# A change to a kernel

A Trainium2 kernel in raw Bass. Each change is traced through the code before it is run; then its result is given, and at the end why.

## The inputs

The reference program's inputs, by name, type and shape:

~~~text
x: float32 [2, 256, 64, 64]
L0_conv_gn_gamma: float32 [256]
L0_conv_gn_beta: float32 [256]
L0_conv_w_qkv: float32 [768, 256]
L0_conv_w_proj: float32 [256, 256]
L0_conv_b_proj: float32 [256]
L1_conv_W: float32 [256, 4]
L1_conv_b: float32 [256]
L2_conv_w1: float32 [64, 256]
L2_conv_bn1_g: float32 [64]
L2_conv_bn1_b: float32 [64]
L2_conv_bn1_m: float32 [64]
L2_conv_bn1_v: float32 [64]
L2_conv_woff: float32 [27, 64, 3, 3]
L2_conv_boff: float32 [27]
L2_conv_w2: float32 [64, 64, 3, 3]
L2_conv_dcn_b: float32 [64]
L2_conv_bn2_g: float32 [64]
L2_conv_bn2_b: float32 [64]
L2_conv_bn2_m: float32 [64]
L2_conv_bn2_v: float32 [64]
L2_conv_w3: float32 [256, 64]
L2_conv_bn3_g: float32 [256]
L2_conv_bn3_b: float32 [256]
L2_conv_bn3_m: float32 [256]
L2_conv_bn3_v: float32 [256]
L3_conv_gn1_g: float32 [256]
L3_conv_gn1_b: float32 [256]
L3_conv_dw1: float32 [256, 1, 7, 7]
L3_conv_pw1: float32 [18, 256, 1, 1]
L3_conv_pwb1: float32 [18]
L3_conv_w1: float32 [256, 256, 3, 3]
L3_conv_b1: float32 [256]
L3_conv_gn2_g: float32 [256]
L3_conv_gn2_b: float32 [256]
L3_conv_dw2: float32 [256, 1, 7, 7]
L3_conv_pw2: float32 [18, 256, 1, 1]
L3_conv_pwb2: float32 [18]
L3_conv_w2: float32 [256, 256, 3, 3]
L3_conv_b2: float32 [256]
~~~

## The kernel

This version passes the check below. Parts that the changes do not touch are left out, as marked.

~~~python
from contextlib import ExitStack
import numpy as np
import concourse.bass as bass
from concourse import mybir
F32, F16, I32 = mybir.dt.float32, mybir.dt.float16, mybir.dt.int32
ALU = mybir.AluOpType
ACT = mybir.ActivationFunctionType
AX = mybir.AxisListType
B, C, H, W = 2, 256, 64, 64
PIX = H * W
CH = C // 128
NT = PIX // 128
# ... lines 13 to 15 left out
CHUNK = 512
NCH = PIX // CHUNK
TY = H + 2
KK = 9
# ... lines 20 to 29 left out
GN0_G, GN0_B, BN3_G, BN3_B, BN3_M, BN3_V, GN1_G, GN1_B, B1, GN2_G, GN2_B, B2 = range(12)
BN1_G, BN1_B, BN1_M, BN1_V, DCN_B, BN2_G, BN2_B, BN2_M, BN2_V = range(9)
def program(nc, x, wqkv, wproj, pos_l, pos_r, vec, vec64, w1, woff, boff, w2, w3, dw, pw, pwb, wd,
            ident, mean32, mean8, sel2, sel3, base2, base3, out):
    ctx = ExitStack()
    with ctx:
        def sb(name, shape, dt=F32):
            return ctx.enter_context(nc.sbuf_tensor(name, shape, dt))
        def sem(name):
            return ctx.enter_context(nc.semaphore(name))
        table64 = nc.dram_tensor("corners64", (TY * TY, 4 * CB), F32, kind="Internal").ap()
        table256 = nc.dram_tensor("corners256", (TY * TY, 4 * C), F32, kind="Internal").ap()
        X = sb("X", [128, CH, PIX])
# ... lines 43 to 60 left out
        bnst = sb("bnst", [128, CH, 8, 6])
# ... lines 62 to 70 left out
        bn3b = sb("bn3b", [128, CH])
# ... lines 72 to 76 left out
        class Carver:
            def __init__(self, start=0):
                self.at = start
            def f32(self, *dims, parts=128, dt=F32):
                n = int(np.prod(dims))
                words = n if dt != F16 else n // 2
                view = arena[0:parts, self.at:self.at + words]
# ... lines 84 to 107 left out
        POSL = [att.f32(2, C, parts=38) for _ in range(2)]
        bot = Carver()
        HP2 = bot.f32(PW2 * PW2, parts=CB)
        STG2 = [bot.f32(CHUNK, parts=CB) for _ in range(2)]
        TS2 = [bot.f32(4, CB) for _ in range(2)]
        T2 = [bot.f32(CHUNK, parts=3 * O2) for _ in range(2)]
# ... lines 114 to 120 left out
        IDX2 = bot.f32(NT + 5, KK, dt=I32)
        IS2 = bot.f32(4, KK, dt=I32)
# ... lines 123 to 125 left out
        H2 = [bot.f32(128, parts=CB) for _ in range(2)]
        dcn = Carver()
        OUT = dcn.f32(CH, PIX)
        hole = dcn.at
        HP7 = dcn.f32(CH, PW7 * PW7)
        after = dcn.at
# ... lines 132 to 134 left out
        T3 = [dcn.f32(CHUNK, parts=7 * O3) for _ in range(2)]
# ... lines 136 to 138 left out
        TAPS = NCH * KK
# ... lines 140 to 152 left out
        ZERO = Carver().f32(4 * C)
        ps = ctx.enter_context(nc.psum_tensor("ps", [128, 8, CHUNK], F32))
        psf = ps[:, :, :].rearrange("p a b -> p (a b)")
        loaded = sem("loaded")
        dve_step = sem("dve_step")
        act_step = sem("act_step")
        pool_step = sem("pool_step")
        zeroed = sem("zeroed")
        base_loaded = sem("base_loaded")
# ... lines 162 to 167 stand in the diff
        aol_free = sem("aol_free")
        unit_ready = sem("unit_ready")
        unit_copied = sem("unit_copied")
        key_cast = sem("key_cast")
        query_cast = sem("query_cast")
        mx_ready = sem("mx_ready")
        mx_done = sem("mx_done")
        mstat_ready = sem("mstat_ready")
        aux_ready = sem("aux_ready")
# ... lines 177 to 207 left out
        is_ready = sem("is_ready")
# ... lines 209 to 213 left out
        e_free = sem("e_free")
# ... lines 215 to 229 left out
        arrived = sem("arrived")
        go_act = sem("go_act")
        go_dve = sem("go_dve")
        go_pe = sem("go_pe")
        go_pool = sem("go_pool")
# ... lines 235 to 241 left out
        def chunk(n):
            return bass.ds(n * CHUNK, CHUNK)
# ... lines 244 to 259 left out
        for g in range(STEPS // 2):
            if rows_in(g) is not None:
                aux.append(("rows", rows_in(g)))
            if sums_in(g) is not None:
# ... lines 264 to 269 left out
        def _(sp):
            def load_x(b):
                for i in range(4):
                    at = slice(i * PIX // 4, (i + 1) * PIX // 4)
                    sp.dma_start(X[:, :, at], x[bass.ds(b, 1), :, at].rearrange("o (a p) n -> p (o a) n", p=128)).then_inc(x_part[i], 16)
# ... lines 275 to 279 left out
            for dst, src in first_loads:
                sp.dma_start(dst, src).then_inc(norm_loaded, 16)
# ... lines 282 to 287 left out
            sp.sem_inc(go_act, 1)
            sp.sem_inc(go_dve, 1)
            sp.sem_inc(go_pe, 1)
            sp.sem_inc(go_pool, 1)
            for dst, src in loads:
                sp.dma_start(dst, src).then_inc(loaded, 16)
# ... lines 294 to 306 left out
            def table_writes(p, n, stage, table, cc):
# ... lines 308 to 310 left out
                for dy in range(2):
                    for dx in range(2):
                        for r in range(2):
                            dst = rows[bass.ds(8 * n + r + 1 - dy, 4, 2), 1 - dx:1 - dx + W, 2 * dy + dx, :]
                            sp.dma_start(dst.rearrange("y x c -> x y c"),
                                             stage[r * W:(r + 1) * W, :, :]).then_inc(ts_free[p], 16)
            for b in range(B):
# ... lines 318 to 325 left out
                sp.sem_inc(go_act, 1)
                sp.sem_inc(go_dve, 1)
                sp.sem_inc(go_pe, 1)
                sp.sem_inc(go_pool, 1)
# ... lines 330 to 334 left out
                with sp.Fori(0, NCH // 2) as n2:
                    for p in range(2):
# ... lines 337 to 339 left out
                        for q in range(2):
                            sp.dma_start(POSL[p][32 * q:32 * q + 6], pos_l[:, bass.ds(2 * n, 2), :]).then_inc(aol_ready[p], 16)
# ... lines 342 to 361 left out
                sp.sem_inc(go_act, 1)
                sp.sem_inc(go_dve, 1)
                sp.sem_inc(go_pe, 1)
                sp.sem_inc(go_pool, 1)
# ... lines 366 to 369 left out
                sp.sem_inc(go_act, 1)
                sp.sem_inc(go_dve, 1)
                sp.sem_inc(go_pe, 1)
                sp.sem_inc(go_pool, 1)
                with sp.Fori(0, NCH // 2) as n2:
# ... lines 375 to 381 left out
                sp.sem_inc(go_act, 1)
                sp.sem_inc(go_dve, 1)
                sp.sem_inc(go_pe, 1)
                sp.sem_inc(go_pool, 1)
# ... lines 386 to 388 left out
                sp.sem_inc(go_act, 1)
                sp.sem_inc(go_dve, 1)
                sp.sem_inc(go_pe, 1)
                sp.sem_inc(go_pool, 1)
                with sp.Fori(0, NT) as t:
                    sp.wait_ge(weighted, 1)
                    sp.sem_inc(weighted, -1)
                    sp.sem_inc(pr_ready, 1)
                    sp.sem_inc(g2_free, 1)
                sp.sem_inc(pr_ready, 1)
                sp.drain().then_inc(arrived, 1)
                sp.wait_ge(arrived, 5)
                sp.sem_inc(arrived, -5)
                sp.sem_inc(go_act, 1)
# ... lines 403 to 415 stand in the diff
                    sp.drain().then_inc(arrived, 1)
                    sp.wait_ge(arrived, 5)
                    sp.sem_inc(arrived, -5)
                    sp.sem_inc(go_act, 1)
                    sp.sem_inc(go_dve, 1)
                    sp.sem_inc(go_pe, 1)
                    sp.sem_inc(go_pool, 1)
                    with sp.Fori(0, NCH // 2) as n2:
# ... lines 424 to 430 left out
                    sp.sem_inc(go_act, 1)
                    sp.sem_inc(go_dve, 1)
                    sp.sem_inc(go_pe, 1)
                    sp.sem_inc(go_pool, 1)
# ... lines 435 to 439 left out
                    sp.sem_inc(go_act, 1)
                    sp.sem_inc(go_dve, 1)
                    sp.sem_inc(go_pe, 1)
                    sp.sem_inc(go_pool, 1)
                    def samples_done():
                        sp.wait_ge(half_done, 1)
                        sp.sem_inc(half_done, -1)
                        sp.sem_inc(acc_free, 1)
                        sp.sem_inc(samp_ready, 1)
                        sp.sem_inc(g_free, 2)
                    def group_done(g):
                        for oh in range(CH):
# ... lines 452 to 457 stand in the diff
                    with sp.Fori(0, 2 * KK) as i:
                        samples_done()
                    with sp.Fori(1, NCH) as g:
                        with sp.Fori(0, 4) as i:
                            samples_done()
                        group_done(g - 1)
                        with sp.Fori(4, 2 * KK) as i:
                            samples_done()
                    sp.sem_inc(samp_ready, 2)
                    group_done(NCH - 1)
                    if layer == 1:
                        sp.wait_ge(fo_sent, 16 * NCH * CH)
                        sp.sem_inc(fo_sent, -16 * NCH * CH)
# ... lines 471 to 473 left out
                    sp.sem_inc(go_act, 1)
                    sp.sem_inc(go_dve, 1)
                    sp.sem_inc(go_pe, 1)
                    sp.sem_inc(go_pool, 1)
        @block.gpsimd
        def _(pool):
# ... lines 480 to 490 left out
            pool.wait_ge(go_pool, 1)
            pool.sem_inc(go_pool, -1)
# ... lines 493 to 499 left out
            for b in range(B):
# ... lines 501 to 510 left out
                pool.wait_ge(go_pool, 1)
                pool.sem_inc(go_pool, -1)
# ... lines 513 to 527 left out
                for n in range(STEPS):
# ... lines 529 to 532 left out
                    if kc == 1:
                        pool.tensor_tensor(SUMS[u % 2][:, 0, :], P[(n - 1) % 4][:, 0, :], P[n % 4][:, 0, :],
                                           ALU.add).then_inc(sum_a, 2)
                    elif kc > 1:
                        pool.wait_ge(sum_a, n)
                        pool.tensor_tensor(SUMS[u % 2][:, 0, :], SUMS[u % 2][:, 0, :], P[n % 4][:, 0, :],
                                           ALU.add).then_inc(sum_a, 1)
# ... lines 540 to 545 left out
                pool.wait_ge(go_pool, 1)
                pool.sem_inc(go_pool, -1)
# ... lines 548 to 550 left out
                pool.memset(IDX2[:, NT:NT + 5, :], 0).then_inc(pool_step, 1)
# ... lines 552 to 554 left out
                pool.wait_ge(go_pool, 1)
                pool.sem_inc(go_pool, -1)
                pool.drain().then_inc(arrived, 1)
                pool.wait_ge(go_pool, 1)
                pool.sem_inc(go_pool, -1)
                pool.drain().then_inc(arrived, 1)
                pool.wait_ge(go_pool, 1)
                pool.sem_inc(go_pool, -1)
                with pool.Fori(0, NT // 4) as t4:
                    for q in range(4):
                        p = q % 2
                        pool.wait_ge(is_ready, 1)
                        pool.sem_inc(is_ready, -1)
                        pool.wait_ge(g2_free, 1)
                        pool.sem_inc(g2_free, -1)
                        for k in range(KK):
                            pool.indirect_dma_start(G2[p][:, k, :], None, table64,
# ... lines 572 to 580 stand in the diff
                for layer in range(2):
                    pool.memset(HP7.rearrange("p a n -> p (a n)"), 0.0).then_inc(pool_step, 1)
                    pool.wait_ge(pool_step, 1)
                    pool.sem_inc(pool_step, -1)
                    pool.memset(IDX3[:, TAPS * 4:], 0).then_inc(pool_step, 1)
                    pool.wait_ge(pool_step, 1)
                    pool.sem_inc(pool_step, -1)
                    pool.memset(W4_3[:, TAPS * 16:], 0.0).then_inc(pool_step, 1)
                    pool.wait_ge(pool_step, 1)
# ... lines 590 to 592 left out
                    pool.wait_ge(go_pool, 1)
                    pool.sem_inc(go_pool, -1)
                    pool.drain().then_inc(arrived, 1)
                    pool.wait_ge(go_pool, 1)
                    pool.sem_inc(go_pool, -1)
                    pool.drain().then_inc(arrived, 1)
                    pool.wait_ge(go_pool, 1)
                    pool.sem_inc(go_pool, -1)
                    with pool.Fori(0, TAPS // 3) as i:
                        for k in range(3):
                            pool.wait_ge(is_ready, 1)
                            pool.sem_inc(is_ready, -1)
                            for t in range(4):
# ... lines 606 to 608 left out
                                pool.indirect_dma_start(
                                    G3[4 * k + t].rearrange("p a c -> p (a c)"), None, table256,
                                    bass.IndirectOffsetOnAxis(ap=IS3[:, k, t:t + 1], axis=0)).then_inc(g_ready[k][t // 2], 16)
                    pool.wait_ge(is_ready, 3)
                    pool.sem_inc(is_ready, -3)
                    pool.drain().then_inc(arrived, 1)
                    pool.wait_ge(go_pool, 1)
                    pool.sem_inc(go_pool, -1)
        @block.tensor
        def _(pe):
            mm, tr = nc.tensor.matmul, nc.tensor.transpose
            pe.drain().then_inc(arrived, 1)
            pe.wait_ge(go_pe, 1)
            pe.sem_inc(go_pe, -1)
# ... lines 623 to 627 left out
            def offset_conv(table, img, halves, pw_, ksize, wts, tbuf, no, sel, written_out=False):
                ko = ksize * no
                n = 4 * pw_
                def rows(blk, p):
                    pe.wait_ge(image_ready, 1)
                    pe.sem_inc(image_ready, -1)
                    for j in range(2):
                        first = True
                        for half in range(halves):
                            for ky in range(ksize):
                                last = mm(ps[0:ko, 2 + 2 * p + j, 0:n], wts(half, ky),
                                          img(half)[:, bass.ds((8 * blk + 4 * j + ky) * pw_, n)],
# ... lines 640 to 659 left out
                if written_out:
                    for n2 in range(NCH // 2 - 2):
                        two(n2)
                else:
                    with pe.Fori(0, NCH // 2 - 2) as n2:
                        two(n2)
                for p in range(2):
                    table(NCH - 2 + p, p)
                    rows(NCH - 3 + p, 1 - p)
                    shifted(p)
                rows(NCH - 1, 1)
                shifted(0)
                shifted(1)
            for b in range(B):
                gn_means(mean32_s)
                pe.drain().then_inc(arrived, 1)
                pe.wait_ge(go_pe, 1)
                pe.sem_inc(go_pe, -1)
                def unit(i):
# ... lines 679 to 681 left out
                    if kind == "v":
                        for k in range(2):
                            t = 2 * c + k
                            for half in range(CH):
                                last = mm(ps[:, i % 4, k * C:(k + 1) * C], X[:, half, t * 128:(t + 1) * 128],
                                          wqkv_s[:, half, 2 * C:3 * C], start=(half == 0), stop=(half == CH - 1))
                    else:
                        at = "qk".index(kind) * C + pair * 128
                        for half in range(CH):
                            last = mm(ps[:, i % 4, :], wqkv_s[:, half, at:at + 128],
                                      X[:, half, c * CHUNK:(c + 1) * CHUNK], start=(half == 0), stop=(half == CH - 1))
# ... lines 693 to 758 left out
                for g in range(STEPS // 2):
# ... lines 760 to 765 left out
                    if rows_in(g) is not None:
# ... lines 767 to 770 left out
                    if sums_in(g) is not None:
# ... lines 772 to 776 left out
                for n2 in range(NCH // 2):
                    for p in range(2):
# ... lines 779 to 783 left out
                        for oh in range(CH):
                            for half in range(CH):
                                mm(ps[:, 2 * p + oh, :], wproj_s[:, half, oh * 128:(oh + 1) * 128],
                                   QF[half][:, chunk(2 * n2 + p)], start=(half == 0), stop=False)
                        for k in range(2):
                            for oh in range(CH):
                                group = slice(32 * oh, 32 * oh + 6)
                                last = mm(ps[:, 2 * p + oh, k * C:(k + 1) * C], POSL[p][group, k, oh * 128:(oh + 1) * 128],
                                          pos_r_s[group, :], start=False, stop=(k == 1), tile_position=(32 * oh, 0))
                        last.then_inc(proj_ready, 2)
                pe.drain().then_inc(arrived, 1)
                pe.wait_ge(go_pe, 1)
                pe.sem_inc(go_pe, -1)
                pe.drain().then_inc(arrived, 1)
                pe.wait_ge(go_pe, 1)
                pe.sem_inc(go_pe, -1)
                def conv1(n):
                    pe.wait_ge(h1_free, 2)
                    pe.sem_inc(h1_free, -2)
                    for half in range(CH):
                        for q in range(2):
                            last = mm(ps[q * CB:(q + 1) * CB, 0, :], w1_s[:, half, :], X[:, half, chunk(n + q)],
                                      start=(half == 0), stop=(half == CH - 1), tile_position=(0, q * CB))
                    last.then_inc(h1_ready, 2)
                def table2(n, p):
# ... lines 809 to 816 left out
                    if p == 1 and n < NCH - 1:
# ... lines 818 to 822 left out
                pe.wait_ge(go_pe, 1)
                pe.sem_inc(go_pe, -1)
                pe.drain().then_inc(arrived, 1)
                pe.wait_ge(go_pe, 1)
                pe.sem_inc(go_pe, -1)
# ... lines 828 to 837 left out
                def mixed(p):
# ... lines 839 to 847 left out
                    pe.wait_ge(e_free, 1)
                    pe.sem_inc(e_free, -1)
                    for oh in range(CH):
                        last = mm(ps[:, 3 + p, oh * 128:(oh + 1) * 128], w3_s[:, oh * 128:(oh + 1) * 128],
                                  H2[p], start=True, stop=True)
                    last.then_inc(e_ready, 1)
                summed(0)
                with pe.Fori(0, NT // 2) as t2:
                    for p in range(2):
                        summed(1 - p)
                        mixed(p)
                pe.wait_ge(smt_ready, 2)
                pe.sem_inc(smt_ready, -2)
# ... lines 861 to 869 stand in the diff
                    pe.wait_ge(go_pe, 1)
                    pe.sem_inc(go_pe, -1)
                    def table3(n, p):
                        pe.wait_ge(stage_ready, 2)
                        pe.sem_inc(stage_ready, -2)
                        pe.wait_ge(tp_free, 1)
                        pe.sem_inc(tp_free, -1)
                        for t in range(4):
                            for half in range(CH):
# ... lines 879 to 884 left out
                    pe.wait_ge(go_pe, 1)
                    pe.sem_inc(go_pe, -1)
                    pe.drain().then_inc(arrived, 1)
                    pe.wait_ge(go_pe, 1)
                    pe.sem_inc(go_pe, -1)
# ... lines 890 to 898 left out
                    def tap(k):
# ... lines 900 to 902 left out
                        for oh in range(CH):
                            for half in range(CH):
                                last = mm(ps[:, 6 + oh, :],
                                          WD[:, k, half, oh * 128:(oh + 1) * 128], ST[k % 3][:, half, :],
# ... lines 907 to 912 left out
                    with pe.Fori(0, NCH) as g:
# ... lines 914 to 919 left out
                    pe.wait_ge(go_pe, 1)
                    pe.sem_inc(go_pe, -1)
        @block.scalar
        def _(act):
            af = nc.scalar.activation
            act.drain().then_inc(arrived, 1)
            act.wait_ge(go_act, 1)
            act.sem_inc(go_act, -1)
            def normed_chunks(norm):
                norm(0, 0)
                norm(1, 1)
                with act.Fori(0, NCH // 2 - 1) as n2:
# ... lines 932 to 934 left out
            for b in range(B):
                act.wait_ge(scalar_in, 1)
                act.sem_inc(scalar_in, -1)
                af(X[:, 1, :], X[:, 1, :], ACT.Identity, scale=gsc[:, 1:2], bias=gbi[:, 1:2]).then_inc(act_step, 1)
                act.wait_ge(act_step, 1)
                act.sem_inc(act_step, -1)
                act.drain().then_inc(arrived, 1)
                act.wait_ge(go_act, 1)
                act.sem_inc(go_act, -1)
                def row_copy(i):
                    act.wait_ge(aux_ready, aux_at[("rows", i)] + 1)
                    af(MROW[i // 4 % 2][:, i % 4 * 128:(i % 4 + 1) * 128], ps[:, 7, 0:128], ACT.Copy,
                       scale=1.0 / (HALF_SCALE ** 2 * ROW_COEF)).then_inc(aux_done, 1)
                def sums_copy(u):
# ... lines 949 to 951 left out
                    af(RC, ps[:, 7, :], ACT.Copy).then_inc(aux_done, 1)
                def weights(n):
# ... lines 954 to 958 left out
                    af(P[n % 4].rearrange("p h q -> p (h q)"),
                       ps[:, 2 * (n % 2):2 * (n % 2) + 2, :].rearrange("p h q -> p (h q)"),
                       ACT.Exp, scale=float(D) ** -0.5).then_inc(p_ready, 1)
                def raw_output(u):
# ... lines 963 to 965 left out
                    af(ORAW[u % 2], ps[:, 6, :], ACT.Copy).then_inc(o_done, 1)
                def unit_copy(i):
# ... lines 968 to 973 left out
                    af(to, ps[:, i % 4, :], ACT.Copy).then_inc(unit_copied, 1)
# ... lines 975 to 981 left out
                for g in range(STEPS // 2):
                    weights(2 * g)
                    weights(2 * g + 1)
                    if rows_in(g) is not None:
                        row_copy(rows_in(g))
                    if sums_in(g) is not None:
# ... lines 988 to 993 left out
                act.wait_ge(go_act, 1)
                act.sem_inc(go_act, -1)
                act.drain().then_inc(arrived, 1)
                act.wait_ge(go_act, 1)
                act.sem_inc(go_act, -1)
                def norm2(n, p):
# ... lines 1000 to 1004 left out
                    af(STG2[p], ps[half, 0, :], ACT.Relu, scale=bnf1[half, 0:1], bias=bnf1[half, 1:2]).then_inc(stage_ready, 1)
                    af(HP2.rearrange("p (y x) -> p y x", y=PW2)[:, bass.ds(8 * n + 1, 8), 1:1 + W],
                            ps[half, 0, :].rearrange("p (y x) -> p y x", x=W), ACT.Relu,
                            scale=bnf1[half, 0:1], bias=bnf1[half, 1:2]).then_inc(act_step, 1)
                    act.wait_ge(act_step, 1)
                    act.sem_inc(act_step, -1)
# ... lines 1011 to 1015 left out
                act.wait_ge(go_act, 1)
                act.sem_inc(go_act, -1)
                af(MASK2, OFF2[:, :, O3:O2], ACT.Sigmoid).then_inc(mask_ready, 1)
                act.drain().then_inc(arrived, 1)
                act.wait_ge(go_act, 1)
                act.sem_inc(go_act, -1)
                def staged2(t, q):
                    p = q % 2
                    act.wait_ge(smt_ps, 1)
                    act.sem_inc(smt_ps, -1)
                    act.sem_inc(pr_free, 1)
                    af(SMT2[p][:, 0:4, :].rearrange("p a b -> p (a b)"), ps[:, 6 * p, :],
# ... lines 1028 to 1048 stand in the diff
                for layer in range(2):
                    src = X[:, :, :] if layer == 0 else OUT
                    act.drain().then_inc(arrived, 1)
                    act.wait_ge(go_act, 1)
                    act.sem_inc(go_act, -1)
                    def norm3(n, p):
                        act.wait_ge(stage_free, 1)
                        act.sem_inc(stage_free, -1)
                        for half in range(CH):
                            af(STG3[p][:, half, :], src[:, half, chunk(n)], ACT.Relu,
                                   scale=gsc[:, half:half + 1], bias=gbi[:, half:half + 1]).then_inc(stage_ready, 1)
                        for half in range(CH):
                            padded = HP7[:, half, :].rearrange("p (y x) -> p y x", y=PW7)
                            af(padded[:, bass.ds(8 * n + 3, 8), 3:3 + W],
                                   src[:, half, chunk(n)].rearrange("p (y x) -> p y x", x=W), ACT.Relu,
                                   scale=gsc[:, half:half + 1], bias=gbi[:, half:half + 1]).then_inc(act_step, 1)
                        act.wait_ge(act_step, 2)
                        act.sem_inc(act_step, -2)
# ... lines 1067 to 1070 left out
                    act.wait_ge(go_act, 1)
                    act.sem_inc(go_act, -1)
                    act.drain().then_inc(arrived, 1)
                    act.wait_ge(go_act, 1)
                    act.sem_inc(go_act, -1)
                    def weights(j, k):
                        af(WS3[:, k, :], W4_3[:, bass.ds(j * 16, 16)], ACT.Copy).then_inc(act_step, 1)
                    def products(i, k):
                        act.wait_ge(act_step, 1)
                        act.sem_inc(act_step, -1)
                        for h in range(2):
                            act.wait_ge(acc_free, 1)
                            act.sem_inc(acc_free, -1)
                            act.wait_ge(g_ready[k][h], (i + 1 + (2 * b + layer) * (TAPS // 3)) * 32)
                            act.sem_inc(gathers_seen, 1)
                            for t in (2 * h, 2 * h + 1):
                                af(ps[:, h, (t % 2) * C:(t % 2 + 1) * C], G3[4 * k + t][:, 0, :], ACT.Copy,
                                       scale=WS3[:, k, 4 * t:4 * t + 1]).then_inc(prod_ready, 1)
                        weights(3 * i + k + 1, (k + 1) % 3)
                        af(IS3[:, k, :], IDX3[:, bass.ds((3 * i + k + 3) * 4, 4)], ACT.Copy).then_inc(is_ready, 1)
                    def staged(k):
# ... lines 1092 to 1095 left out
                        for half in range(CH):
                            af(ST[k][:, half, :], ps[:, 2 + half, :], ACT.Copy).then_inc(st_ready, 1)
                    def output(g):
                        for oh in range(CH):
                            act.wait_ge(o_ready, 1)
                            act.sem_inc(o_ready, -1)
                            if oh == CH - 1:
                                act.sem_inc(st_free, 1)
                            af(OUT[:, oh, chunk(g)], ps[:, 6 + oh, :], ACT.Identity,
                                    bias=vec_s[:, B1, oh:oh + 1]).then_inc(evicted, 1)
                    def three(i, begins=False, evict=None):
                        for k in range(3):
                            products(i, k)
                            if k > 0 or not begins:
                                staged((k - 1) % 3)
                            if k == 1 and evict is not None and layer == 0:
                                output(evict)
                    weights(0, 0)
                    af(IS3.rearrange("p a t -> p (a t)"), IDX3[:, 0:12], ACT.Copy).then_inc(is_ready, 3)
                    three(0, begins=True)
                    with act.Fori(1, 3) as k3:
                        three(k3)
                    with act.Fori(1, NCH) as g:
                        three(3 * g, evict=g - 1)
                        with act.Fori(1, 3) as k3:
                            three(3 * g + k3)
                    staged(2)
                    if layer == 0:
                        output(NCH - 1)
                    act.wait_ge(act_step, 1)
                    act.sem_inc(act_step, -1)
# ... lines 1127 to 1129 left out
                    act.wait_ge(go_act, 1)
                    act.sem_inc(go_act, -1)
        @block.vector
        def _(dve):
# ... lines 1134 to 1142 left out
            dve.sem_inc(e_free, 2)
# ... lines 1144 to 1150 left out
            dve.wait_ge(go_dve, 1)
            dve.sem_inc(go_dve, -1)
            def fold(sc, bi, g, bb, m, var, extra=None):
                v.tensor_scalar(sc, var, EPS, None, ALU.add).then_inc(dve_step, 1)
# ... lines 1155 to 1162 left out
                if extra is None:
# ... lines 1164 to 1169 left out
                else:
# ... lines 1171 to 1173 left out
                    v.tensor_tensor(bi, bi, sc, ALU.mult).then_inc(dve_step, 1)
                    dve.wait_ge(dve_step, 1)
                    dve.sem_inc(dve_step, -1)
                    v.tensor_tensor(bi, bi, bb, ALU.add).then_inc(dve_step, 1)
                    dve.wait_ge(dve_step, 1)
                    dve.sem_inc(dve_step, -1)
            def col(i):
                return vec64_s[:, i:i + 1]
            fold(bnf[:, 0:1], bnf[:, 1:2], col(BN1_G), col(BN1_B), col(BN1_M), col(BN1_V))
# ... lines 1183 to 1198 stand in the diff
                dve.wait_ge(dve_step, 1)
                dve.sem_inc(dve_step, -1)
                v.tensor_tensor(gsq[:, :], mv[:, :, 0], mv[:, :, 0], ALU.mult).then_inc(dve_step, 1)
                dve.wait_ge(dve_step, 1)
                dve.sem_inc(dve_step, -1)
                v.tensor_tensor(mv[:, :, 1], mv[:, :, 1], gsq[:, :], ALU.add).then_inc(dve_step, 1)
                dve.wait_ge(dve_step, 1)
                dve.sem_inc(dve_step, -1)
                dve.sem_inc(gn_stat, 1)
# ... lines 1208 to 1218 left out
                v.tensor_scalar(grs[:, :], gvar[:, :], EPS, None, ALU.add).then_inc(dve_step, 1)
# ... lines 1220 to 1224 left out
                v.tensor_tensor(gsc[:, :], grs[:, :], vec_s[:, gamma, :], ALU.mult).then_inc(dve_step, 1)
# ... lines 1226 to 1230 left out
                v.tensor_tensor(gbi[:, :], vec_s[:, beta, :], gtm[:, :], ALU.subtract).then_inc(dve_step, 1)
                dve.wait_ge(dve_step, 1)
                dve.sem_inc(dve_step, -1)
            def table_and_offsets(stage, pv, off, base, ksize, pw_, tbuf, sel, no):
# ... lines 1235 to 1245 left out
                def block(blk, p):
                    for kx in range(ksize):
                        for j in range(2):
# ... lines 1249 to 1258 left out
                            else:
                                ins = v.scalar_tensor_tensor(rows, moved, sel[:, kx:kx + 1], rows,
                                                             op0=ALU.mult, op1=ALU.add)
                            ins.then_inc(chain if kx < ksize - 1 else t_ready, 1)
                    dve.sem_inc(chain, -2 * (ksize - 1))
                    at = bass.ds(blk * 4 * no, 4 * no)
                    dve.wait_ge(off_ready, 1)
                    dve.sem_inc(off_ready, -1)
                    v.tensor_tensor(off.rearrange("p a b -> p (a b)")[:, at], ps[:, 6 + p, 0:4 * no],
                                        base.rearrange("p a b -> p (a b)")[:, at], ALU.add).then_inc(off_free, 1)
                tiles(0)
                tiles(1)
                with dve.Fori(0, NCH // 2 - 1) as n2:
# ... lines 1272 to 1274 left out
                for p in range(2):
                    block(NCH - 2 + p, p)
            def corners(off, co, fr, fl, w4, idx, sorted_by, mask=None):
# ... lines 1278 to 1299 left out
                v.scalar_tensor_tensor(co[:, :, 0:KK], fl2[:, :, :, 0], float(TY), fl2[:, :, :, 1],
                                            op0=ALU.mult, op1=ALU.add).then_inc(dve_step, 1)
# ... lines 1302 to 1306 left out
                v.tensor_scalar(co, fr, -1.0, 1.0, ALU.mult, ALU.add).then_inc(dve_step, 1)
                dve.wait_ge(dve_step, 1)
                dve.sem_inc(dve_step, -1)
                if mask is not None:
# ... lines 1311 to 1317 left out
                dve.wait_ge(dve_step, 1)
                dve.sem_inc(dve_step, -1)
                v.tensor_tensor(w4(1), sorted_by(cy[:, :, :, 0]), sorted_by(fy[:, :, :, 1]), ALU.mult).then_inc(dve_step, 1)
                dve.wait_ge(dve_step, 1)
                dve.sem_inc(dve_step, -1)
                v.tensor_tensor(w4(2), sorted_by(fy[:, :, :, 0]), sorted_by(cy[:, :, :, 1]), ALU.mult).then_inc(dve_step, 1)
                dve.wait_ge(dve_step, 1)
                dve.sem_inc(dve_step, -1)
                v.tensor_tensor(w4(3), sorted_by(fy[:, :, :, 0]), sorted_by(fy[:, :, :, 1]), ALU.mult).then_inc(dve_step, 1)
# ... lines 1327 to 1333 stand in the diff
                dve.sem_inc(dve_step, -1)
                dve.drain().then_inc(arrived, 1)
                dve.wait_ge(go_dve, 1)
                dve.sem_inc(go_dve, -1)
                def cast_keys(i):
                    _, pair, c = units[i]
                    dve.wait_ge(unit_copied, i + 1)
                    v.tensor_scalar(KH[pair][:, c * CHUNK:(c + 1) * CHUNK], KF[pair][:, c * CHUNK:(c + 1) * CHUNK],
                                    HALF_SCALE, None, ALU.mult).then_inc(key_cast, 1)
                def maximum(m):
# ... lines 1344 to 1347 left out
                    v.tensor_reduce(mxp[i % 2][:, :, j], ps[:, 4:6, :], AX.X, ALU.max).then_inc(mx_done, 1)
# ... lines 1349 to 1353 left out
                    v.tensor_reduce(MSTAT.rearrange("p (h a) -> p h a", h=2)[:, :, 0], mxp[i % 2], AX.X, ALU.max,
                                    negate=True).then_inc(mstat_ready, 1)
                def add_b(n):
# ... lines 1357 to 1362 left out
                    if kc == 1:
                        v.tensor_tensor(SUMS[u % 2][:, 1, :], P[(n - 1) % 4][:, 1, :], P[n % 4][:, 1, :],
                                        ALU.add).then_inc(sum_b, 2)
                    else:
                        dve.wait_ge(sum_b, n)
                        v.tensor_tensor(SUMS[u % 2][:, 1, :], SUMS[u % 2][:, 1, :], P[n % 4][:, 1, :],
                                        ALU.add).then_inc(sum_b, 1)
# ... lines 1370 to 1395 left out
                with dve.Fori(0, NCH // 2) as n2:
                    for p in range(2):
                        for oh in range(CH):
                            at = chunk(2 * n2 + p)
                            dve.wait_ge(proj_ready, 1)
                            dve.sem_inc(proj_ready, -1)
                            if oh == CH - 1:
                                dve.sem_inc(aol_free, 1)
                            v.tensor_tensor(X[:, oh, at], ps[:, 2 * p + oh, :], X[:, oh, at], ALU.add).then_inc(proj_free, 1)
                dve.drain().then_inc(arrived, 1)
                dve.wait_ge(go_dve, 1)
                dve.sem_inc(go_dve, -1)
                dve.wait_ge(base_loaded, 16)
                dve.sem_inc(base_loaded, -16)
                v.tensor_tensor(BASE2, BASE2, boff_s[:, :].unsqueeze(1).to_broadcast([128, NT, O2]), ALU.add).then_inc(dve_step, 1)
# ... lines 1411 to 1413 left out
                dve.wait_ge(go_dve, 1)
                dve.sem_inc(go_dve, -1)
                table_and_offsets(TS2, ps[:, 1, 0:4 * CB], OFF2, BASE2, 3, PW2, T2, sel2_s, O2)
                dve.drain().then_inc(arrived, 1)
                dve.wait_ge(go_dve, 1)
                dve.sem_inc(go_dve, -1)
                corners(OFF2, CO2, FR2, FL2, lambda c: W4_2[:, :, :, c], IDX2[:, 0:NT, :], lambda ap: ap, MASK2)
                dve.drain().then_inc(arrived, 1)
                dve.wait_ge(go_dve, 1)
                dve.sem_inc(go_dve, -1)
                def weigh(t, turn, p):
                    w = ps[:, 5, p * KK * 4:(p + 1) * KK * 4]
                    v.tensor_copy(w, W4_2.rearrange("p a k c -> p (a k c)")[:, bass.ds(t * KK * 4, KK * 4)]).then_inc(dve_step, 1)
                    dve.wait_ge(dve_step, 1)
                    dve.sem_inc(dve_step, -1)
                    dve.wait_ge(pr_free, 1)
                    dve.sem_inc(pr_free, -1)
                    dve.wait_ge(g2_ready[p], (turn + 1 + b * (NT // 2)) * 16 * KK)
                    dve.sem_inc(gathers_seen, 1)
                    v.tensor_tensor(PR2[p].rearrange("p q (k c) -> p k q c", k=KK),
# ... lines 1434 to 1468 stand in the diff
                                             pw_s[:, layer, half, :].unsqueeze(1).to_broadcast([128, 49, O3]),
                                             ALU.mult).then_inc(dve_step, 1)
                        dve.wait_ge(dve_step, 1)
                        dve.sem_inc(dve_step, -1)
                    dve.drain().then_inc(arrived, 1)
                    dve.wait_ge(go_dve, 1)
                    dve.sem_inc(go_dve, -1)
                    dve.wait_ge(wd_loaded, 32)
                    v.tensor_tensor(BASE3, BASE3, pwb_s[:, layer, :].unsqueeze(1).to_broadcast([128, NT, O3]),
                                         ALU.add).then_inc(dve_step, 1)
# ... lines 1479 to 1482 left out
                    dve.wait_ge(go_dve, 1)
                    dve.sem_inc(go_dve, -1)
                    corners(OFF3, OFF3, FR3, FL3,
                            lambda c: W4_3[:, 0:TAPS * 16].rearrange("p (g k t c) -> p c g t k", g=NCH, k=KK, t=4)[:, c],
                            IDX3[:, 0:TAPS * 4].rearrange("p (g k t) -> p g t k", g=NCH, k=KK),
                            lambda ap: ap.rearrange("p (g t) k -> p g t k", g=NCH))
                    dve.drain().then_inc(arrived, 1)
                    dve.wait_ge(go_dve, 1)
                    dve.sem_inc(go_dve, -1)
                    def output(g):
                        for oh in range(CH):
                            dve.wait_ge(o_ready, 1)
                            dve.sem_inc(o_ready, -1)
                            if oh == CH - 1:
                                dve.sem_inc(st_free, 1)
                            v.scalar_tensor_tensor(OUT[:, oh, chunk(g)], ps[:, 6 + oh, :],
                                                   vec_s[:, B2, oh:oh + 1], X[:, oh, chunk(g)],
                                                   op0=ALU.add, op1=ALU.add).then_inc(evicted, 1)
                    def sampled(k, h):
                        dve.wait_ge(prod_ready, 2)
                        dve.sem_inc(prod_ready, -2)
                        for corner in range(1, 4):
                            for t in (2 * h, 2 * h + 1):
# ... lines 1506 to 1508 left out
                                last = v.scalar_tensor_tensor(SAMP[k][:, t, :] if corner == 3 else acc,
                                                              G3[4 * k + t][:, corner, :],
                                                              WS3[:, k, 4 * t + corner:4 * t + corner + 1], acc,
                                                              op0=ALU.mult, op1=ALU.add)
                                if corner < 3:
                                    last.then_inc(chain, 1)
                        last.then_inc(half_done, 1)
                        dve.sem_inc(chain, -4)
                    def three(evict=None):
                        for k in range(3):
                            sampled(k, 0)
# ... lines 1520 to 1533 stand in the diff
def constants():
    ident = np.eye(128, dtype=np.float32)
    mean32 = np.kron(np.eye(4), np.full((32, 32), 1 / 32)).astype(np.float32)
    mean8 = np.kron(np.eye(16), np.full((8, 8), 1 / 8)).astype(np.float32)
    sel2 = np.zeros((3 * O2, 3 + O2), np.float32)
    sel3 = np.zeros((7 * O3, 7 + O3), np.float32)
    for sel, ks, no in ((sel2, 3, O2), (sel3, 7, O3)):
        for kx in range(ks):
# ... lines 1542 to 1598 left out
~~~

## The check

Each version is built for the chip and then run in the instruction-level simulator with its race detector on. The run must end, and the outputs must be finite and agree with the reference within bounds. A version can fail by a data race, a semaphore race, a deadlock, NaN or inf, wrong values, a read of memory that it has not written, or a refusal by the build. The simulator fills memory that was never written with NaN and refuses most reads of bytes that still belong to an earlier tile.

## Change 1, to the kernel above

~~~diff
--- before.py
+++ after.py
@@ -162,6 +162,9 @@
         x_part = [sem(f"x_part{i}") for i in range(4)]
         norm_loaded = sem("norm_loaded")
         gn_stat = sem("gn_stat")
+        chunk_summed = sem("chunk_summed")
+        chunk_final = sem("chunk_final")
+        out_written = sem("out_written")
         gn_mean = sem("gn_mean")
         aol_ready0 = sem("aol_ready0")
         aol_ready1 = sem("aol_ready1")
@@ -403,13 +406,6 @@
                 sp.sem_inc(go_dve, 1)
                 sp.sem_inc(go_pe, 1)
                 sp.sem_inc(go_pool, 1)
-                sp.drain().then_inc(arrived, 1)
-                sp.wait_ge(arrived, 5)
-                sp.sem_inc(arrived, -5)
-                sp.sem_inc(go_act, 1)
-                sp.sem_inc(go_dve, 1)
-                sp.sem_inc(go_pe, 1)
-                sp.sem_inc(go_pool, 1)
                 for layer in range(2):
                     sp.dma_start(WD, wd[layer]).then_inc(wd_loaded, 16)
                     sp.dma_start(BASE3, base3).then_inc(wd_loaded, 16)
@@ -452,6 +448,8 @@
                             sp.wait_ge(evicted, 1)
                             sp.sem_inc(evicted, -1)
                             sp.sem_inc(o_free, 1)
+                            if layer == 0:
+                                sp.sem_inc(out_written, 1)
                             if layer == 1:
                                 sp.dma_start(out[bass.ds(b, 1), oh * 128:(oh + 1) * 128, chunk(g)]
                                                  .rearrange("o p n -> p (o n)"), OUT[:, oh, chunk(g)]).then_inc(fo_sent, 16)
@@ -572,9 +570,6 @@
                                                     bass.IndirectOffsetOnAxis(ap=IS2[:, q, k:k + 1], axis=0)).then_inc(g2_ready[p], 16)
                 pool.wait_ge(is_ready, 5)
                 pool.sem_inc(is_ready, -5)
-                pool.drain().then_inc(arrived, 1)
-                pool.wait_ge(go_pool, 1)
-                pool.sem_inc(go_pool, -1)
                 pool.drain().then_inc(arrived, 1)
                 pool.wait_ge(go_pool, 1)
                 pool.sem_inc(go_pool, -1)
@@ -861,9 +856,6 @@
                 pe.drain().then_inc(arrived, 1)
                 pe.wait_ge(go_pe, 1)
                 pe.sem_inc(go_pe, -1)
-                pe.drain().then_inc(arrived, 1)
-                pe.wait_ge(go_pe, 1)
-                pe.sem_inc(go_pe, -1)
                 for layer in range(2):
                     gn_means(mean8_s)
                     pe.drain().then_inc(arrived, 1)
@@ -1028,21 +1020,27 @@
                        ACT.Copy).then_inc(smt_ready, 1)
                     af(SMT2[p][0:CB, 4, :], ps[0:CB, 6 * p + 1, 0:128], ACT.Copy).then_inc(smt_ready, 1)
                     af(IS2[:, q, :], IDX2[:, bass.ds(t + 4, 1), :].rearrange("p a k -> p (a k)"), ACT.Copy).then_inc(is_ready, 1)
-                af(IS2.rearrange("p a k -> p (a k)"), IDX2[:, 0:4, :].rearrange("p a k -> p (a k)"), ACT.Copy).then_inc(is_ready, 4)
-                staged2(0, 0)
-                with act.Fori(0, NT // 4) as t4:
+                def final(c):
+                    act.wait_ge(chunk_summed, 1)
+                    act.sem_inc(chunk_summed, -1)
+                    for oh in range(CH):
+                        last = af(X[:, oh, chunk(c)], X[:, oh, chunk(c)], ACT.Relu, bias=bn3b[:, oh:oh + 1])
+                    last.then_inc(chunk_final, 1)
+                def four(t4, done=None):
                     for q in range(4):
                         p = q % 2
                         staged2(4 * t4 + q + 1, (q + 1) % 4)
                         act.wait_ge(d_ready, 1)
                         act.sem_inc(d_ready, -1)
                         af(H2[p], ps[0:CB, 2, 0:128], ACT.Relu, scale=bnf[:, 2:3], bias=bnf[:, 3:4]).then_inc(h2_ready, 1)
-                act.drain().then_inc(arrived, 1)
-                act.wait_ge(go_act, 1)
-                act.sem_inc(go_act, -1)
-                af(X[:, 0, :], X[:, 0, :], ACT.Relu, bias=bn3b[:, 0:1]).then_inc(act_step, 1)
-                act.wait_ge(act_step, 1)
-                act.sem_inc(act_step, -1)
+                        if q == 2 and done is not None:
+                            final(done)
+                af(IS2.rearrange("p a k -> p (a k)"), IDX2[:, 0:4, :].rearrange("p a k -> p (a k)"), ACT.Copy).then_inc(is_ready, 4)
+                staged2(0, 0)
+                four(0)
+                with act.Fori(1, NT // 4) as t4:
+                    four(t4, t4 - 1)
+                final(NCH - 1)
                 act.drain().then_inc(arrived, 1)
                 act.wait_ge(go_act, 1)
                 act.sem_inc(go_act, -1)
@@ -1183,16 +1181,11 @@
             fold(bnf[:, 2:3], bnf[:, 3:4], col(BN2_G), col(BN2_B), col(BN2_M), col(BN2_V), col(DCN_B))
             fold(bn3s[:, :], bn3b[:, :], vec_s[:, BN3_G, :], vec_s[:, BN3_B, :], vec_s[:, BN3_M, :],
                  vec_s[:, BN3_V, :])
-            def group_norm(src, gamma, beta, parts=()):
-                for c in range(8):
-                    if parts and c % 2 == 0:
-                        dve.wait_ge(parts[c // 2], 16)
-                        dve.sem_inc(parts[c // 2], -16)
-                    for half in range(CH):
-                        last = v.bn_stats(bnst[:, half, c, :], src[:, half, c * 512:(c + 1) * 512])
-                last.then_inc(dve_step, 1)
-                dve.wait_ge(dve_step, 1)
-                dve.sem_inc(dve_step, -1)
+            def statistics(src, c):
+                for half in range(CH):
+                    last = v.bn_stats(bnst[:, half, bass.ds(c, 1), :].rearrange("p a b -> p (a b)"), src[:, half, chunk(c)])
+                return last
+            def group_norm(gamma, beta):
                 for half in range(CH):
                     last = v.bn_aggr(mv[:, half, :], bnst[:, half, :, :].rearrange("p a b -> p (a b)"))
                 last.then_inc(dve_step, 1)
@@ -1327,7 +1320,15 @@
                 dve.wait_ge(dve_step, 1)
                 dve.sem_inc(dve_step, -1)
             for b in range(B):
-                group_norm(X[:, :, :], GN0_G, GN0_B, x_part)
+                for c in range(8):
+                    if c % 2 == 0:
+                        dve.wait_ge(x_part[c // 2], 16)
+                        dve.sem_inc(x_part[c // 2], -16)
+                    last = statistics(X, c)
+                last.then_inc(dve_step, 1)
+                dve.wait_ge(dve_step, 1)
+                dve.sem_inc(dve_step, -1)
+                group_norm(GN0_G, GN0_B)
                 dve.sem_inc(scalar_in, 1)
                 v.tensor_scalar(X[:, 0, :], X[:, 0, :], gsc[:, 0:1], gbi[:, 0:1], ALU.mult, ALU.add).then_inc(dve_step, 1)
                 dve.wait_ge(dve_step, 1)
@@ -1434,35 +1435,52 @@
                                     G2[p].rearrange("p k (q c) -> p k q c", q=4),
                                     w.rearrange("p (k q) -> p k q", q=4).unsqueeze(3).to_broadcast([128, KK, 4, CB]),
                                     ALU.mult).then_inc(weighted, 1)
-                def residual(t, p):
+                def residual(t, p, ends_chunk=False):
                     dve.wait_ge(e_ready, 1)
                     dve.sem_inc(e_ready, -1)
                     at = bass.ds(t * 128, 128)
                     for oh in range(CH):
                         last = v.scalar_tensor_tensor(X[:, oh, at], ps[:, 3 + p, oh * 128:(oh + 1) * 128],
                                                       bn3s[:, oh:oh + 1], X[:, oh, at], op0=ALU.mult, op1=ALU.add)
-                    last.then_inc(e_free, 1)
+                    if ends_chunk:
+                        last.then_inc(dve_step, 1)
+                        dve.wait_ge(dve_step, 1)
+                        dve.sem_inc(dve_step, -1)
+                        dve.sem_inc(chunk_summed, 1)
+                        dve.sem_inc(e_free, 1)
+                    else:
+                        last.then_inc(e_free, 1)
+                def chunk_statistics(c):
+                    dve.wait_ge(chunk_final, 1)
+                    dve.sem_inc(chunk_final, -1)
+                    return statistics(X, c)
+                def four(t4, done=None):
+                    for q in range(4):
+                        weigh(4 * t4 + 2 + q, 2 * t4 + 1 + q // 2, q % 2)
+                        residual(4 * t4 + q, q % 2, q == 3)
+                        if q == 2 and done is not None:
+                            chunk_statistics(done)
                 weigh(0, 0, 0)
                 weigh(1, 0, 1)
-                with dve.Fori(0, NT // 2 - 1) as t2:
-                    for p in range(2):
-                        weigh(2 * t2 + 2 + p, t2 + 1, p)
-                        residual(2 * t2 + p, p)
+                four(0)
+                with dve.Fori(1, NT // 4 - 1) as t4:
+                    four(t4, t4 - 1)
+                for p in range(2):
+                    weigh(NT - 2 + p, NT // 2 - 1, p)
+                    residual(NT - 4 + p, p)
+                chunk_statistics(NCH - 2)
                 residual(NT - 2, 0)
-                residual(NT - 1, 1)
+                residual(NT - 1, 1, True)
                 dve.wait_ge(pr_free, 3)
                 dve.sem_inc(pr_free, -1)
-                dve.drain().then_inc(arrived, 1)
-                dve.wait_ge(go_dve, 1)
-                dve.sem_inc(go_dve, -1)
-                v.tensor_scalar(X[:, 1, :], X[:, 1, :], bn3b[:, 1:2], 0.0, ALU.add, ALU.max).then_inc(dve_step, 1)
+                chunk_statistics(NCH - 1).then_inc(dve_step, 1)
                 dve.wait_ge(dve_step, 1)
                 dve.sem_inc(dve_step, -1)
                 dve.drain().then_inc(arrived, 1)
                 dve.wait_ge(go_dve, 1)
                 dve.sem_inc(go_dve, -1)
                 for layer in range(2):
-                    group_norm(X[:, :, :] if layer == 0 else OUT, (GN1_G, GN2_G)[layer], (GN1_B, GN2_B)[layer])
+                    group_norm((GN1_G, GN2_G)[layer], (GN1_B, GN2_B)[layer])
                     for half in range(CH):
                         v.tensor_tensor(WO[:, half, :, :].rearrange("p a (b o) -> p (a b) o", o=O3),
                                              dw_s[:, layer, half, :].unsqueeze(2).to_broadcast([128, 49, O3]),
@@ -1520,14 +1538,24 @@
                             if k == 1 and evict is not None and layer == 1:
                                 output(evict)
                             sampled(k, 1)
+                    def out_statistics(c):
+                        dve.wait_ge(out_written, CH)
+                        dve.sem_inc(out_written, -CH)
+                        return statistics(OUT, c)
                     with dve.Fori(0, 3) as k3:
                         three()
                     with dve.Fori(1, NCH) as g:
                         three(evict=g - 1)
-                        with dve.Fori(1, 3) as k3:
-                            three()
+                        three()
+                        if layer == 0:
+                            out_statistics(g - 1)
+                        three()
                     if layer == 1:
                         output(NCH - 1)
+                    else:
+                        out_statistics(NCH - 1).then_inc(dve_step, 1)
+                        dve.wait_ge(dve_step, 1)
+                        dve.sem_inc(dve_step, -1)
                     dve.drain().then_inc(arrived, 1)
                     dve.wait_ge(go_dve, 1)
                     dve.sem_inc(go_dve, -1)
~~~

### Trace

1. The diff, hunk by hunk.
- Three semaphores: `chunk_summed`, `chunk_final`, `out_written`.
- SP drops one five-way barrier before `for layer`. In `group_done` it adds `out_written` +1 per evicted half in layer 0.
- Pool and PE each drop one arrive/wait pair.
- ACT: `final(c)` applies ReLU with `bn3b` to both halves of X chunk c. `four` replaces the loop body. The whole-row ReLU of half 0 and one barrier go.
- DVE: `group_norm` loses its bn_stats part to `statistics(src, c)`, which writes `bnst[:, half, c]`. The first group norm calls it inline after `x_part`.
- DVE: `residual` gains `ends_chunk`. `four` and `chunk_statistics` are new, and the ReLU of half 1 and one barrier go.
- DVE, tap phase: `out_statistics` on OUT in layer 0, and the inner Fori is unrolled.

2. Are the barriers still balanced? SP, Pool, PE, ACT and DVE each lose exactly one. ACT had a drain before its ReLU and one after, and keeps the latter. DVE is the same. SP still waits `arrived` for 5 and gives four go signals. The waits lost ordered residual → ReLU → statistics, so the new semaphores must carry that order. After the remaining barrier come `WD`/`BASE3` loads, the `HP7` memset and `gn_means`, which previously followed the same drains.

3. DVE trips, with NT = 32 and NCH = 8. Before the loop, tiles 0 and 1 are weighed. `four(0)` weighs 2..5 with turns 1,1,2,2 and does residuals 0..3. Fori(1, 7) takes t4 = 1..6. At t4 = 3 it weighs 14..17 (turns 7,7,8,8) and does residuals 12..15. At t4 = 6 it weighs 26..29 and does residuals 24..27. The tail weighs 30 and 31 at turn 15, and residuals 28..31 follow. Turn equals tile // 2 everywhere, so the `g2_ready` thresholds stay the same.

4. Counts of the handoff. `ends_chunk` fires at q = 3 for t4 = 0..6 and at tile 31: eight `chunk_summed`. ACT calls `final(t4 - 1)` for t4 = 1..7 (chunks 0..6), then `final(7)`: eight. DVE takes statistics of 0..5 in the loop, 6 in the tail and 7 at the end: eight. Each semaphore returns to zero for the second batch.

5. Does ACT and DVE waiting on each other close a cycle? At t4, DVE waits for `chunk_final` after `residual(4*t4+2)`. ACT reaches `final(t4-1)` after `staged2(4*t4+3)` and H2 of tile 4*t4+2. The staging needs tile 4*t4+3 weighed, which is q = 1 of this same DVE trip. H2 of tile 4*t4+2 was needed already for the residual just done. `chunk_summed` for t4-1 came from the previous trip. In a middle trip, t4 = 3: DVE has weighed 16 and done residual 14; ACT needs staging 15 and H2 14. No cycle.

6. The tail of the same question. DVE waits for chunk 6 after residual 29, with 31 weighed. ACT at t4 = 7, q = 2 needs staging 31 and H2 of tile 30. PE tile 29 needed 30 `e_free` tokens: 2 initial plus residuals 0..27, all present, and 28, 29 are done too. Then `residual(31, True)` gives `chunk_summed`, ACT finishes `staged2(32, 0)` and H2 31, then `final(7)`. The `pr_free` wait of 3 is 2 initial (inferred from the old balance) + 33 stagings - 32 weighs; DVE decrements only 1, as before. This ends.

7. Can `final(c)` meet an unfinished residual on X? DVE runs `last.then_inc(dve_step, 1)` and `dve.wait_ge(dve_step, 1)` before `dve.sem_inc(chunk_summed, 1)`. The increment therefore does not leave the sequencer ahead of the write. The oh = 0 write and earlier tiles precede on DVE, whose queue the Trainium skill states to be strict FIFO, with the next op held until the pipe drains. Other residuals in flight touch different columns.

8. Can statistics read before ReLU lands? `last.then_inc(chunk_final, 1)` sits on ACT's oh = 1 instruction, and `chunk_statistics` waits for it. Only oh = 1 carries the increment. The page on PSUM states that the ScalarE queue is strict FIFO and that engine-attached updates fire on completion, so oh = 0 has gone before it.

9. Semaphore values. `chunk_summed` for t4 is raised at q = 3, after DVE waited for `chunk_final` of t4-1, which ACT issues after its decrement. `chunk_final` for c+1 follows a `chunk_summed` that DVE raises after decrementing for c. Neither exceeds 1. `e_free` now gets a sequencer increment every fourth tile, but it follows a completed `dve_step`; over a batch it is 32 increments for 32 takes.

10. `out_written`: SP adds 2 per group after ACT's two `evicted`. SP runs `group_done(g-1)` after four samples of group g, and DVE waits after six taps, twelve samples. Those later samples need ACT products issued after `output(g-1)`, which stands at k == 1 of ACT's first `three`. So the eviction is issued and SP has its four samples: no cycle. For g = 1: chunk 0; g = 4: chunk 3; g = 7: chunk 6; the end takes chunk 7 after `output(NCH - 1)`. Sixteen increments, eight takes of 2. SP's next pair needs samples DVE makes only after its decrement.

11. The unrolled taps: `three(evict)`, `three()`, statistics, `three()` is still three calls of three taps per group. OUT chunk g-1 is not rewritten by ACT while DVE reads it; ACT moves to chunk g.

12. Who writes `bnst` before each `bn_aggr`? Batch start: eight inline chunks, with `dve_step` waited for. Layer 0: chunks 0..7 of X, the last waited for. Layer 1: chunks 0..7 of OUT, the last waited for. Layer 0's `bn_aggr` precedes the overwriting on the same engine. Values are taken after ReLU, as before.

13. Operand legality. `bnst[:, half, bass.ds(c, 1), :]` rearranged gives [128, 6], the old shape; the same idiom stands on `IDX2`. Inputs are 512 wide as before. `final` is SBUF to SBUF with a [128, 1] bias, so no bank is touched. ReLU plus bias on half 1 equals the old add and max with 0. Three more semaphores are few, though the total is not printed.

14. Weighing. No fault was found. The riskiest access is ACT's in-place write of an X chunk while DVE continues; the `dve_step` wait before `chunk_summed` closes it, and `chunk_final` closes the read after it. The remaining doubt lies in hidden lines of `mixed` and the product chain. The forecast is a pass.

Verdict before the run: it passes the check (chance of passing: 88 in 100).

### Result

The version passed the check. It also gave the right result on a Trainium2 chip.

## Why change 1 passed

A near version failed with a semaphore race:

~~~text
SemaphoreRace: PE (I-11880) decrements semaphore 165:e_free from 2 to 1 and is not ordered after DVE (I-34189)'s wait for it >= 2, which this update can make false again after DVE (I-34187) (incremented it to 2) met it: on hardware the wait may pass before that, after it, or never.
~~~

From that version to this one:

~~~diff
--- before.py
+++ after.py
@@ -1436,5 +1436,5 @@
                                     w.rearrange("p (k q) -> p k q", q=4).unsqueeze(3).to_broadcast([128, KK, 4, CB]),
                                     ALU.mult).then_inc(weighted, 1)
-                def residual(t, p):
+                def residual(t, p, ends_chunk=False):
                     dve.wait_ge(e_ready, 1)
                     dve.sem_inc(e_ready, -1)
@@ -1443,5 +1443,12 @@
                         last = v.scalar_tensor_tensor(X[:, oh, at], ps[:, 3 + p, oh * 128:(oh + 1) * 128],
                                                       bn3s[:, oh:oh + 1], X[:, oh, at], op0=ALU.mult, op1=ALU.add)
-                    last.then_inc(e_free, 1)
+                    if ends_chunk:
+                        last.then_inc(dve_step, 1)
+                        dve.wait_ge(dve_step, 1)
+                        dve.sem_inc(dve_step, -1)
+                        dve.sem_inc(chunk_summed, 1)
+                        dve.sem_inc(e_free, 1)
+                    else:
+                        last.then_inc(e_free, 1)
                 def chunk_statistics(c):
                     dve.wait_ge(chunk_final, 1)
@@ -1451,9 +1458,7 @@
                     for q in range(4):
                         weigh(4 * t4 + 2 + q, 2 * t4 + 1 + q // 2, q % 2)
-                        residual(4 * t4 + q, q % 2)
+                        residual(4 * t4 + q, q % 2, q == 3)
                         if q == 2 and done is not None:
                             chunk_statistics(done)
-                    dve.wait_ge(e_free, 2)
-                    dve.sem_inc(chunk_summed, 1)
                 weigh(0, 0, 0)
                 weigh(1, 0, 1)
@@ -1466,7 +1471,5 @@
                 chunk_statistics(NCH - 2)
                 residual(NT - 2, 0)
-                residual(NT - 1, 1)
-                dve.wait_ge(e_free, 2)
-                dve.sem_inc(chunk_summed, 1)
+                residual(NT - 1, 1, True)
                 dve.wait_ge(pr_free, 3)
                 dve.sem_inc(pr_free, -1)
~~~

The riskiest place is the handoff of X chunk c from `residual` on DVE to `final(c)` on ACT, which rewrites the chunk in place. DVE needs proof that its own last write has completed before it raises `chunk_summed`.

The passing version takes that proof from `last.then_inc(dve_step, 1)`, `dve.wait_ge(dve_step, 1)`, `dve.sem_inc(dve_step, -1)`. In the printed code only DVE waits on `dve_step` or lowers it, so no other engine can take the count away. `e_free` is raised afterwards, so PE still gets its token.

The near version attached `then_inc(e_free, 1)` and then ran `dve.wait_ge(e_free, 2)`. PE consumes that semaphore in `mixed`: `pe.wait_ge(e_free, 1)`, `pe.sem_inc(e_free, -1)`. Its message names this: I-34187 raised `e_free` to 2, DVE's I-34189 waits for `>= 2`, and PE's I-11880 lowers it to 1, unordered with that wait. If PE takes the token first, DVE, which alone raises `e_free`, may stay at the wait; that outcome was not run.

The deciding rule, that a decrement must be ordered after any wait it can make false again, comes from the message. In the other direction, `last.then_inc(chunk_final, 1)` with DVE's wait orders ReLU before `statistics`.

The trace in hindsight. Step 7 decided it: the increment waits for `dve_step`. One supporting clause there is overstated: "the next op held until the pipe drains". The Trainium skill's VectorE page holds an instruction only on a change of start quadrant or after certain pointer-scalar operands, and adds that an op not held starts earlier. The order of the oh = 0 write therefore rests on DVE's in-order queue. The recounted tiles, turns, eight handoffs and sixteen `out_written` increments stand. Step 12's closing sentence, "Values are taken after ReLU, as before", holds only for layer 0's statistics on X: the batch-start statistics read X as loaded, and layer 1's read OUT, which ACT writes with `ACT.Identity`. Step 6 names residual 31 before H2 of tile 31, but `mixed` reads `H2[p]` to make the `e_ready` which that residual waits for, so H2 comes first; its conclusion is unchanged. Step 6 also inferred the initial `pr_free`, which is set in lines left out, and step 14 left `mixed` and the product chain open; the pass, with a right result on the chip, settles those for this version. No step asked why `e_free` could not have served as the completion test.

To carry over. When a barrier is replaced by a chunk handoff, check that the producer's wait for its own completion uses a semaphore that no other engine decrements unordered with that wait; a token semaphore with a concurrent consumer, such as `e_free`, cannot serve.
